# A change to a kernel

A Trainium2 kernel in raw Bass. Each change is traced through the code before it is run; then its result is given, and at the end why.

## The inputs

From the reference program:

~~~python
kernel_name = 'mk_flamingo_gated_d1_seqx_r4_f62d6f'
~~~

The reference program's inputs, by name, type and shape:

~~~text
x: float32 [16, 100, 512]
ctx_2048: float32 [16, 361, 512]
mask_BxS2_bf1: bool [16, 361]
g_xattn: float32 [1]
g_ffn: float32 [1]
L0_xattn_Wq: float32 [512, 512]
L0_xattn_Wk: float32 [512, 128]
L0_xattn_Wv: float32 [512, 128]
L0_xattn_Wo: float32 [512, 512]
L0_ffn_w_gate: float32 [2048, 512]
L0_ffn_w_up: float32 [2048, 512]
L0_ffn_w_down: float32 [512, 2048]
L0_ffn_ln_weight: float32 [2048]
~~~

## The kernel

This version passes the check below. Parts that the changes do not touch are left out, as marked.

~~~python
from contextlib import ExitStack
import concourse.bass as bass
from concourse import mybir
F32 = mybir.dt.float32
F32R = mybir.dt.float32r
BF16 = mybir.dt.bfloat16
U8 = mybir.dt.uint8
U16 = mybir.dt.uint16
ALU = mybir.AluOpType
ACT = mybir.ActivationFunctionType
AX_X = mybir.AxisListType.X
P = 128
B, SQ, D = 16, 100, 512
SK = 361
SKP = SK + 1
CT_BUFS = 3
G, HPG, DH = 4, 4, 32
H = G * HPG
HQ = HPG * SQ
C = D // P
CTW = C * SK + 1
F = 2048
FC = F // P
NJ = F // 512
T = B * SQ
NT, TAIL = T // P, T % P
KT = 121
KT_AT = [0, 120, 240]
KT_USED = [120, 120, 121]
UNITS = len(KT_AT) * G
PAIRS = H // 2
ROWS_S = 3 * DH + 5
ROWS = ROWS_S + 2
XG = 4
WCH = 3 * C
QCH = 1024
QN = WCH * F // QCH
MASKED = float(2 ** 100)
ROUND = float(1.5 * 2 ** 23)
MIDDLE = 2 ** 14
LN_EPS, Q_EPS, RMS_EPS = 1e-5, 1e-5, 1e-6
ABS_EARLY = 5
ABS_AT = {2: 5, 4: 6, 6: 7, 8: 8, 10: 9, 12: 10, 14: 11}
SCORES_AT = {8 + i: (i // 4, 2 * (i % 4)) for i in range(8)}
QK_STEPS = {5: 0, 9: 1, 13: 2}
SLOTS = 4
LATE_SLOT = 3
STORED_K = 2 * SKP * 4
QUANT_BYTES = QCH * 2
NORMALISE_BEHIND = {3: (0, 1), 5: (2,)}
O_TILES = (2, 3, 4, B)
BEHIND = {0: [("t", 2, 4)],
# ... lines 53 to 59 left out
def flamingo_block(nc, x, ctx_t, mask, gates, wq, wk, wv, wo, w_ffn, ln_w, alibi_q, alibi_k, eye, out):
    base = (nc.sbuf_base + 31) // 32 * 32
    place = [base]
    def at(offset, name, shape, dt):
        return nc.alloc_sbuf_tensor_at(name, shape, dt, offset=offset)
    def size(shape, dt):
        n = 2 if dt == BF16 else 4
        for s in shape[1:]:
            n *= s
        return (n + 31) // 32 * 32
    def new(name, shape, dt):
        t = at(place[0], name, shape, dt)
        place[0] += size(shape, dt)
        return t
    def over(start, *specs):
        got = []
        for name, shape, dt in specs:
            got.append(at(start, name, shape, dt))
            start += size(shape, dt)
        return got, start
    ident = new("ident", [P, P], F32)
# ... lines 81 to 118 left out
    (xl0, xl1, xt0), e = over(r_v, ("xl0", [P, C, HQ], F32R), ("xl1", [P, C, HQ], F32R), ("xt0", [SQ, XG, D], F32))
    assert e <= r_c
    (xh0, xt1), r_x = over(r_p, ("xh0", [P, C, HQ], F32R), ("xt1", [SQ, XG, D], F32))
    assert r_x <= end_a
    xh, xl = [xh0, xh1], [xl0, xl1]
    xt = [xt0, xt1]
    nm_q = new("nm_q", [SQ, 2 * H], F32R)
    nm_t = new("nm_t", [2 * H, SQ], F32R)
    row_max = [new(f"row_max{i}", [SQ, H], F32) for i in range(2)]
    inv_sum = new("inv_sum", [P, HQ], F32)
    sum_kept = new("sum_kept", [P, HQ], F32)
    log_sum = new("log_sum", [P, HQ], F32)
    assert place[0] <= nc.sbuf_usable_end
    end_all = place[0]
# ... lines 133 to 156 left out
    def cols(n):
        used[0] += n
        assert used[0] <= small.shape[1]
        return small[:, used[0] - n:used[0]]
# ... lines 161 to 178 left out
    q_scratch = nc.dram_tensor("q_scratch", [B, 2, P, HQ], F32, kind="Internal").ap()
    m_scratch = nc.dram_tensor("m_scratch", [B, SK], F32, kind="Internal").ap()
# ... lines 181 to 183 left out
    with ctx:
        def psum(name, shape):
            return ctx.enter_context(nc.psum_tensor(name, shape, F32))
        def sem(name):
            return ctx.enter_context(nc.semaphore(name))
        bank = [psum(f"bank{i}", [P, 512]) for i in range(4)]
        wide = [psum(f"wide{i}", [P, 2, 512]) for i in range(2)]
# ... lines 191 to 219 left out
        ct_in = [sem(f"ct_in{i}") for i in range(CT_BUFS)]
        cth_ready, ctl_ready = sem("cth_ready"), sem("ctl_ready")
        k_done, v_done, v_ready = sem("k_done"), sem("v_done"), sem("v_ready")
        kh_ready, kl_ready = sem("kh_ready"), sem("kl_ready")
        qk_in = [sem(f"qk_in{i}") for i in range(SLOTS)]
        s_done, s_maxed = sem("s_done"), sem("s_maxed")
        nm_split, nm_turned, nm_ready, nm_in = sem("nm_split"), sem("nm_turned"), sem("nm_ready"), sem("nm_in")
        st_done, exp_done = sem("st_done"), sem("exp_done")
        pv_done, o_ready = sem("pv_done"), sem("o_ready")
        log_ready, inv_ready, newton_step = sem("log_ready"), sem("inv_ready"), sem("newton_step")
        o_copied = sem("o_copied")
        lnw_in = sem("lnw_in")
        halves_in = sem("halves_in")
# ... lines 233 to 252 left out
        def pairs_loop(eng, first, count, step):
            with eng.Fori(0, count // 2) as i:
                for j in range(2):
                    step(i * 2 + (first + j), (first + j) % 2, i + (first + j) // 2)
        def abs_buffer(n):
            return n % 2 if n < ABS_EARLY else 2 + (n - ABS_EARLY) % 2
        def abs_count(n):
            return (n if n < ABS_EARLY else n - ABS_EARLY) // 2 + 1
        def turned_at(b):
            return wide[1][0:2 * H, 0, 400:400 + SQ] if b == 0 else bank[2][0:2 * H, 400:400 + SQ]
        def qk_count(b):
            return 96 * (b // SLOTS + 1)
        def ffn_steps(eng, step):
            for t in range(3):
                step(t, t % 2, t // 2)
            pairs_loop(eng, 3, 6, step)
            for t, rows in ((9, (P, P, P)), (10, (P, P, TAIL)), (11, (P, P, 0))):
                step(t, t % 2, t // 2, *rows)
        block = ctx.enter_context(nc.Block())
        @block.sync
        def _(sp):
            def load_x(s):
                if s >= 2:
                    sp.wait_ge(xt_done, (s - 1) * C)
                sp.dma_start(xt[s % 2][:, :, :], x[s * XG:(s + 1) * XG].rearrange("b q d -> q b d")).then_inc(x_in[s % 2], 16)
# ... lines 278 to 291 left out
            def store_q(s):
                sp.wait_ge(qh_ready, (s + 1) * HPG)
                sp.wait_ge(ql_ready, (s + 1) * HPG)
                for k in range(XG):
                    sp.dma_start(q_scratch[s * XG + k].rearrange("t p n -> p t n"),
                                 qhl[s % 2][:, k, :, :].bitcast(F32)).then_inc(q_stored[s % 2], 16)
            def load_ct(b):
                if b >= CT_BUFS:
                    sp.wait_ge(v_done, b - CT_BUFS + 1)
                    sp.wait_ge(ctl_ready, b - CT_BUFS + 1)
                sp.dma_start(ct[b % CT_BUFS][:, 0:C * SK], ctx_t[b].rearrange("(p c) s -> p (c s)", p=P)).then_inc(ct_in[b % CT_BUFS], 16)
            for s in range(B // XG):
                store_q(s)
                if s == 0:
                    sp.wait_ge(pads_set, 1)
                if s < CT_BUFS:
                    load_ct(s)
            def store_max(b):
                sp.wait_ge(nm_ready, b + 1)
                for part in range(2):
                    sp.dma_start(qs[b % SLOTS][ROWS_S + part:ROWS_S + part + 1, :, :].bitcast(F32).rearrange("p g (h q) -> p (g h) q", h=HPG),
                                 nm_t[H * part:H * part + H, :].bitcast(F32)).then_inc(nm_in, 16)
            def load_qk(b):
                slot = b % SLOTS
                q, n = q_scratch[b:b + 1], "o t (d g) n -> (o t d) g n"
                for rows, src in ((qs[slot][0:2 * DH], q), (qs[slot][2 * DH:3 * DH], q[:, 0:1])):
                    sp.dma_start(rows.bitcast(F32), src.rearrange(n, g=G)).then_inc(qk_in[slot], 16)
                for third, part in enumerate((0, 0, 1)):
                    sp.dma_start(ks[slot][DH * third:DH * (third + 1)].bitcast(F32),
                                 k_all[:, b, part, :].bitcast(F32)).then_inc(qk_in[slot], 16)
                if b == LATE_SLOT:
                    store_max(1)
                    sp.wait_ge(late_set, 2)
                sp.dma_start(ks[slot][100:101, :, 0:SK].bitcast(F32),
                             m_scratch[b:b + 1].rearrange("(o g) n -> o g n", g=1).broadcast_to([1, G, SK])).then_inc(qk_in[slot], 16)
# ... lines 327 to 350 left out
            def load_xb(t, par, rows=P):
                if not (isinstance(t, int) and t < 2):
                    sp.wait_ge(x1_ready, t - 1)
                for r in range(0, P, rows):
                    sp.dma_start(xb[par][r:r + rows, :], x_rows[bass.ds(t * P, rows)]).then_inc(xb_in[par], 16)
# ... lines 356 to 363 left out
            def store_out(t, par, rows=P):
                sp.wait_ge(out_ready, t + 1)
                sp.dma_start(out_rows[bass.ds(t * P, rows)], ob[par][0:rows, :]).then_inc(out_stored[par], 16)
            def turn_y(t, rows=P):
                if not (isinstance(t, int) and t == 0):
                    sp.wait_ge(down_done, t)
                for n in range(2):
                    sp.wait_ge(y_whole[n], t + 1)
                    sp.dma_start_transpose(yq[:, 8 * n:8 * n + 8, 0:rows],
                                           y_int[0:rows, F // 2 * n:F // 2 * (n + 1)]).then_inc(y_turned[n], 16)
            def turn_xq(t, rows=P):
                sp.wait_ge(x_whole, t)
                if t >= 2:
                    sp.wait_ge(gu_done, (t - 1) * NJ)
                sp.dma_start_transpose(xq[t % 2][:, :, 0:rows], x_int[0:rows, :]).then_inc(xq_turned, 16)
            def turn_y_halves():
                sp.wait_ge(halves_whole, 2)
                sp.dma_start_transpose(yq_halves[:, :, :], y_int[:, 0:F // 2]).then_inc(halves_turned, 16)
# ... lines 382 to 402 left out
        def _(pool):
            def passed():
                pool.sem_inc(pool_passed, 1)
            def x_rstd(s, par, turn):
                pool.wait_ge(mv_done, (s + 1) * XG)
                passed()
                nc.gpsimd.tensor_scalar(var_eps[par][0:SQ, :], mv[par][0:SQ, 1:2 * XG:2], LN_EPS, None, ALU.add).then_inc(var_set, 1)
                pool.wait_ge(var_set, s + 1)
                nc.gpsimd.tensor_tensor(rstd[par][0:SQ, :], var_eps[par][0:SQ, :],
                                        minus_half[0:SQ, :].broadcast_to([SQ, XG]), ALU.pow).then_inc(rstd_set, 1)
            pool.wait_ge(consts_set, 1)
            for s in range(B // XG):
                x_rstd(s, s % 2, s // 2)
            def late_rows():
                pool.wait_ge(kl_ready, B)
                pool.wait_ge(nm_split, 4)
                nc.gpsimd.tensor_copy(qs_late[96:101, :, :], qs[0][96:101, :, :]).then_inc(late_set, 1)
                nc.gpsimd.tensor_copy(ks_late[96:103, :, :], ks[0][96:103, :, :]).then_inc(late_set, 1)
                pool.wait_ge(late_set, 2)
            pool.wait_ge(rstd_set, B // XG)
            pool.wait_ge(alibi_set, 6)
            pool.wait_ge(v_done, B - 2)
            def load_quant(n):
                nc.gpsimd.dma_start(quant_in[n % 2][:, :], w_ffn[n // 2, :, n % 2 * QCH:(n % 2 + 1) * QCH]).then_inc(quant_loaded[n % 2], 16)
            def quantise(n):
# ... lines 428 to 430 left out
                pool.wait_ge(quant_step, n * 2 + 1)
                nc.gpsimd.tensor_scalar(buf, buf, ROUND + 1.0, ROUND - 1.0, ALU.min, ALU.max).then_inc(quant_step, 1)
                pool.wait_ge(quant_step, n * 2 + 2)
                b = min((QUANT_BYTES * (n + 1) - 1) // STORED_K, B - 1)
# ... lines 435 to 445 left out
            def ln_rstd(t, rows=P):
                pool.wait_ge(ln_step, t * 2 + 2)
                passed()
                nc.gpsimd.tensor_scalar(f_ve[0:rows], f_mv[0:rows, 1:2], LN_EPS, None, ALU.add).then_inc(f_rstd_set, 1)
                pool.wait_ge(f_rstd_set, t * 2 + 1)
                nc.gpsimd.tensor_tensor(f_rstd[0:rows], f_ve[0:rows], minus_half[0:rows], ALU.pow).then_inc(f_rstd_set, 1)
            def o_low(t, rows=P):
                pool.wait_ge(oh_ready, t + 1)
                for r in range(0, P, rows):
                    op = nc.gpsimd.tensor_tensor(ol[:, :, r:r + rows], o_t[:, :, bass.ds(t * P, rows)], oh[:, :, r:r + rows].bitcast(F32),
                                                 ALU.subtract)
                op.then_inc(ol_ready, 1)
            def weigh(t, par, blocks, rows=P):
                for j in blocks:
                    if j == 0 and not (isinstance(t, int) and t < 2):
                        pool.wait_ge(y_whole[0], t - 1)
                        pool.wait_ge(y_whole[1], t - 1)
                    pool.wait_ge(h_done, t * NJ + (j + 1))
                    c = slice(512 * j, 512 * j + 512)
                    nc.gpsimd.tensor_tensor(z[par][0:rows, c], h[0:rows, c], lnw[0:rows, c], ALU.mult).then_inc(z_done, 1)
            def y_first(t, par, rows=P):
                pool.wait_ge(y_rounded, t * 2 + 1)
                if not (isinstance(t, int) and t == 0):
                    pool.wait_ge(y_turned[0], t * 16)
                passed()
                nc.gpsimd.tensor_scalar(y_int[0:rows, 0:F // 2], z[par][0:rows, 0:F // 2], -ROUND, 1.0, ALU.add, ALU.mult).then_inc(y_whole[0], 1)
            def rms(t, rows=P):
                pool.wait_ge(rms_sum_set, t + 1)
                passed()
                nc.gpsimd.tensor_scalar(f_var[0:rows], f_cc[0:rows], RMS_EPS, None, ALU.add).then_inc(rms_var_set, 1)
                pool.wait_ge(rms_var_set, t + 1)
                nc.gpsimd.tensor_tensor(f_r[0:rows], f_var[0:rows], minus_half[0:rows], ALU.pow).then_inc(rms_set, 1)
            def keep_x1(t, par, turn, rows=P):
                pool.wait_ge(x1_ready, t + 1)
                if not (isinstance(t, int) and t < 2):
                    pool.wait_ge(out_stored[par], turn * 16)
                passed()
                nc.gpsimd.tensor_copy(ob[par][0:rows, :], x1[par][0:rows, :]).then_inc(x1_kept, 1)
# ... lines 484 to 511 left out
        def _(act):
            def copy_high(dst, src, scale=1.0):
                return nc.scalar.activation(dst, src, ACT.Identity, scale=scale)
            def x_high(s):
                for c in range(C):
                    act.wait_ge(xt_done, s * C + (c + 1))
                    if c == 0 and s > 1:
                        act.wait_ge(q_done, (s - 1) * HPG)
                    copy_high(xh[s % 2][:, c, :], bank[c][:, 0:HQ]).then_inc(xh_ready, 1)
            def load_abs(n):
                if n >= 2 and n not in (ABS_EARLY, ABS_EARLY + 1):
                    act.wait_ge(abs_done, n - 1)
                if n in (ABS_EARLY, ABS_EARLY + 1):
                    act.wait_ge(q_stored[n - ABS_EARLY], 16 * (B // 2))
                buf = abs_buffer(n)
                act.dma_start(abs_bufs[buf][:, :], w_ffn[n]).then_inc(abs_loaded[buf], 16)
            def sum_abs(n):
                buf = abs_buffer(n)
                act.wait_ge(abs_loaded[buf], 16 * abs_count(n))
                nc.scalar.activation(abs_bufs[buf][:, :], abs_bufs[buf][:, :], ACT.Abs,
                                     accum_out=w_abs[:, n:n + 1]).then_inc(abs_done, 1)
            def q_high(s, heads):
                for h in heads:
                    act.wait_ge(q_done, s * HPG + (h + 1))
                    if h == 0 and s > 1:
                        act.wait_ge(q_stored[s % 2], 16 * XG * (s // 2))
                    copy_high(qhl[s % 2][:, :, 0, h * SQ:(h + 1) * SQ], bank4[h][:, 0:HQ].rearrange("p (b q) -> p b q", b=XG),
                              scale=float(DH) ** -0.5).then_inc(qh_ready, 1)
            def split_ctx(b):
                act.wait_ge(ct_in[b % CT_BUFS], 16 * (b // CT_BUFS + 1))
                if b >= 2:
                    act.wait_ge(k_done, b - 1)
                copy_high(cth[b % 2][:, :], ct[b % CT_BUFS][:, :]).then_inc(cth_ready, 1)
            act.wait_ge(wq_in, 16)
            copy_high(wq_h[:, :, :], wq_f[:, :, :]).then_inc(wq_high, 1)
            x_high(0)
            act.wait_ge(wkv_in, 32 * C)
            copy_high(wk_h[:, :, :], wk_f[:, :, :]).then_inc(wk_high, 1)
            act.wait_ge(const_in, 80)
            nc.scalar.activation(gate_t, gate_in, ACT.Tanh).then_inc(gate_done, 1)
# ... lines 552 to 568 left out
            def ctx_step(b):
                if b in ABS_AT and ABS_AT[b] + 1 < WCH:
                    load_abs(ABS_AT[b] + 1)
                if b + 1 < B:
                    split_ctx(b + 1)
                act.wait_ge(v_done, b + 1)
                copy_high(v_all[:, b, :], bank[2 + b % 2][0:KT, 0:3 * P]).then_inc(v_ready, 1)
                act.wait_ge(k_done, b + 1)
                copy_high(k_all[:, b, 0, :], bank[b % 2][:, 0:SKP]).then_inc(kh_ready, 1)
                if b == 12:
                    turned_max(0)
                if b in ABS_AT:
                    sum_abs(ABS_AT[b])
                if b == 0:
                    load_abs(ABS_EARLY)
            def exps(b, *units):
                for j in units:
                    act.wait_ge(st_done, b * UNITS + (j + 1))
                    if j % G == 0 and b > 0:
                        act.wait_ge(pv_done, b * 3 - (2 - j // G))
                    nc.scalar.activation(p_t[:, j, :], bank[j % 2][0:KT, 0:HQ], ACT.Exp).then_inc(exp_done, 1)
            def turned_max(b):
                act.wait_ge(nm_turned, b + 1)
                if b > 0:
                    act.wait_ge(nm_in, b * 32)
                copy_high(nm_t[:, :], turned_at(b)).then_inc(nm_ready, 1)
            def keep_pv(b):
                act.wait_ge(pv_done, b * 3 + 3)
                nc.scalar.activation(o_t[:, :, b * SQ:(b + 1) * SQ], bank[2][:, 0:HQ].rearrange("p (h q) -> p h q", h=HPG),
                                     ACT.Identity).then_inc(o_copied, 1)
            def keep_sums(b):
                if b > 0:
                    act.wait_ge(newton_step, b * 2 - 1)
                nc.scalar.activation(sum_kept[:, :], bank[3][:, 0:HQ], ACT.Identity).then_inc(o_copied, 1)
            def log_sums(b):
                act.wait_ge(o_copied, b * 2 + 2)
                if not (isinstance(b, int) and b == 0):
                    act.wait_ge(o_ready, b)
                nc.scalar.activation(log_sum[:, :], sum_kept[:, :], ACT.Ln).then_inc(log_ready, 1)
            def inverse_sums(b):
                act.wait_ge(log_ready, b + 1)
                nc.scalar.activation(inv_sum[:, :], log_sum[:, :], ACT.Exp, scale=-1.0).then_inc(inv_ready, 1)
            def o_high(t, rows=P):
                if isinstance(t, int) and t < 4:
                    act.wait_ge(o_ready, O_TILES[t])
                if not (isinstance(t, int) and t == 0):
                    act.wait_ge(wo_done, t)
                for r in range(0, P, rows):
                    op = copy_high(oh[:, :, r:r + rows], o_t[:, :, bass.ds(t * P, rows)])
                op.then_inc(oh_ready, 1)
            def xq_round(t, rows=P):
                act.wait_ge(scales_ready, t + 1)
                if isinstance(t, int) and t == 1:
                    act.wait_ge(first_turned, 1)
                elif not (isinstance(t, int) and t == 0):
                    act.wait_ge(x_whole, t - 1)
                nc.scalar.activation(xq_f[0:rows, :], xd[0:rows, :], ACT.Identity,
                                     bias=(round_mid if isinstance(t, int) and t == 0 else round_up)[0:rows],
                                     scale=f_s[0:rows]).then_inc(xq_rounded, 1)
            def xq_whole(t, rows=P):
                act.wait_ge(xq_rounded, t + 1)
                if not (isinstance(t, int) and t == 1):
                    act.wait_ge(xq_turned, (t - 1) * 16)
                nc.scalar.activation(x_int[0:rows, :], xq_f[0:rows, :], ACT.Identity, bias=minus_round[0:rows]).then_inc(x_whole, 1)
            def first_out():
                act.wait_ge(first_turned, 1)
                nc.scalar.activation(xq[0][:, :, :], wide[1][:, 0, :].bitcast(U16)[:, 0:C * P].rearrange("p (c n) -> p c n", c=C),
                                     ACT.Identity, bias=minus_mid).then_inc(first_ready, 1)
# ... lines 637 to 657 left out
            def last_attention_step():
                exps(B - 1, 4, 5)
                log_sums(B - 2)
                inverse_sums(B - 2)
                xq_round(0)
                exps(B - 1, 6, 7)
                first_out()
                exps(B - 1, 8, 9, 10, 11)
# ... lines 666 to 676 left out
            def silu(t, par, j, rows=P):
                if j == 0:
                    act.wait_ge(c_ready, t * 3 + 1)
                act.wait_ge(gu_done, t * NJ + (j + 1))
                if not (isinstance(t, int) and t == 0 and j < 2):
                    act.wait_ge(h_done, t * NJ + (j - 1))
                nc.scalar.activation(silu_g[j % 2][0:rows, :], wide[j % 2][0:rows, 0, :], ACT.Silu,
                                     scale=f_cg[par][0:rows]).then_inc(silu_done, 1)
            def square(t, n, rows):
                act.wait_ge(h_done, t * NJ + 2 * (n + 1))
                if not (isinstance(t, int) and t == 0 and n == 0):
                    act.wait_ge(sq_done, t * 2 + n)
                if n == 0 and not (isinstance(t, int) and t == 0):
                    act.wait_ge(rms_sum_set, t)
                nc.scalar.activation(sq_junk[0:rows, :], h[0:rows, F // 2 * n:F // 2 * (n + 1)], ACT.Square,
                                     accum_out=f_ssq[0:rows, n:n + 1]).then_inc(sq_done, 1)
            def y_round(t, par, n, rows=P):
                if n == 0:
                    act.wait_ge(qs_ready, t + 1)
                half = z[par][0:rows, F // 2 * n:F // 2 * (n + 1)]
                nc.scalar.activation(half, half, ACT.Identity, bias=round_up[0:rows],
                                     scale=f_qs[par][0:rows]).then_inc(y_rounded, 1)
            def y_second(t, par, rows=P):
                act.wait_ge(y_rounded, t * 2 + 2)
                if not (isinstance(t, int) and t == 0):
                    act.wait_ge(y_turned[1], t * 16)
                nc.scalar.activation(y_int[0:rows, F // 2:F], z[par][0:rows, F // 2:F], ACT.Identity,
                                     bias=minus_round[0:rows]).then_inc(y_whole[1], 1)
# ... lines 705 to 732 left out
            def square_halves(j):
                act.wait_ge(h_done, NT * NJ + (j + 1))
                if j == 0:
                    act.wait_ge(sq_done, NT * 2)
                    act.wait_ge(rms_sum_set, NT)
                c = slice(512 * j, 512 * j + 512)
                nc.scalar.activation(sq_junk[:, c], h[:, c], ACT.Square, accum_out=f_ssq[:, j:j + 1]).then_inc(half_sums, 1)
# ... lines 740 to 750 left out
        def _(dve):
# ... lines 752 to 761 left out
            def stats_x(s, par):
# ... lines 763 to 768 left out
                for k in range(XG):
                    dve.wait_ge(bn_done, XG * s + k + 1)
                    nc.vector.bn_aggr(mv[par][0:SQ, 2 * k:2 * k + 2], bn6[par][0:SQ, 6 * k:6 * k + 6]).then_inc(mv_done, 1)
            def norm_x(s, par):
                dve.wait_ge(rstd_set, s + 1)
                for k in range(XG):
                    nc.vector.tensor_scalar(xt[par][:, k, :], xt[par][:, k, :], mv[par][0:SQ, 2 * k:2 * k + 1],
                                            rstd[par][0:SQ, k:k + 1], ALU.subtract, ALU.mult).then_inc(xn_ready, 1)
            def x_low(s):
                for c in range(C):
                    dve.wait_ge(xh_ready, s * C + c + 1)
                    nc.vector.tensor_tensor(xl[s % 2][:, c, :], bank[c][:, 0:HQ], xh[s % 2][:, c, :].bitcast(F32), ALU.subtract).then_inc(xl_ready, 1)
            def q_low(s, heads):
                for h in heads:
                    dve.wait_ge(qh_ready, s * HPG + h + 1)
                    nc.vector.scalar_tensor_tensor(
                        out=qhl[s % 2][:, :, 1, h * SQ:(h + 1) * SQ], in0=bank4[h][:, 0:HQ].rearrange("p (b q) -> p b q", b=XG),
                        scalar=float(DH) ** -0.5, in1=qhl[s % 2][:, :, 0, h * SQ:(h + 1) * SQ].bitcast(F32),
                        op0=ALU.mult, op1=ALU.subtract).then_inc(ql_ready, 1)
            def constant_rows(i):
                dve.wait_ge(const_in, 80)
                nc.vector.tensor_copy(qs[i][96:101, :, :], aq_f[96:101, :, :]).then_inc(alibi_set, 1)
                nc.vector.tensor_copy(ks[i][96:103, :, :], ak_f[96:103, :, :]).then_inc(alibi_set, 1)
            def ctx_low(b):
                dve.wait_ge(cth_ready, b + 1)
                nc.vector.tensor_tensor(ctl[b % 2][:, :], ct[b % CT_BUFS][:, :], cth[b % 2][:, :].bitcast(F32), ALU.subtract).then_inc(ctl_ready, 1)
            stats_x(0, 0)
            norm_x(0, 0)
            dve.wait_ge(wq_high, 1)
            nc.vector.tensor_tensor(wq_l[:, :, :], wq_f[:, :, :], wq_h[:, :, :].bitcast(F32), ALU.subtract).then_inc(wq_low, 1)
            x_low(0)
            stats_x(1, 1)
# ... lines 801 to 803 left out
            dve.wait_ge(wk_high, 1)
            nc.vector.tensor_tensor(wk_l[:, :, :], wk_f[:, :, :], wk_h[:, :, :].bitcast(F32), ALU.subtract).then_inc(wk_low, 1)
            for s in range(B // XG):
                q_low(s, (0, 1))
# ... lines 808 to 818 left out
            def ctx_step(b):
                if b + 1 < B:
                    ctx_low(b + 1)
                dve.wait_ge(kh_ready, b + 1)
                nc.vector.tensor_tensor(k_all[:, b, 1, :], bank[b % 2][:, 0:SKP], k_all[:, b, 0, :].bitcast(F32), ALU.subtract).then_inc(kl_ready, 1)
            def weight_sums():
                dve.wait_ge(abs_done, WCH)
                nc.vector.tensor_reduce(w_sum, w_abs.rearrange("p (m c) -> p m c", m=3), AX_X, ALU.add).then_inc(wstat, 1)
            def weight_scales():
                dve.wait_ge(w_total, 1)
                nc.vector.tensor_scalar(w_mean, bank[3][:, 400:403], 1.0 / (D * F), Q_EPS, ALU.mult, ALU.max).then_inc(wstat, 1)
                dve.wait_ge(wstat, 2)
                nc.vector.reciprocal(w_scale, w_mean).then_inc(w_scale_set, 1)
                nc.vector.tensor_scalar(w_g, w_mean[:, 0:1], 1.0 / 127.0, None, ALU.mult).then_inc(wstat, 1)
                nc.vector.tensor_scalar(w_u, w_mean[:, 1:2], 1.0 / 127.0, None, ALU.mult).then_inc(wstat, 1)
                dve.wait_ge(gate_done, 1)
                nc.vector.tensor_scalar(w_dg, w_mean[:, 2:3], gate_t[:, 1:2], 1.0 / 127.0, ALU.mult, ALU.mult).then_inc(wstat, 1)
            def largest_scores(b, u):
                dve.wait_ge(s_done, b * PAIRS + (u + 1))
                nc.vector.tensor_reduce(row_max[b % 2][:, 2 * u:2 * u + 2], wide[u % 2][0:SQ, :, 0:SK], AX_X, ALU.max).then_inc(s_maxed, 1)
            def split_max(b):
                dve.wait_ge(s_maxed, b * PAIRS + PAIRS)
                if b > 0:
                    dve.wait_ge(nm_turned, b)
                nc.vector.tensor_scalar(nm_q[:, 0:H], row_max[b % 2][:, :], -1.0, None, ALU.mult).then_inc(nm_split, 1)
                dve.wait_ge(nm_split, b * 2 + 1)
                nc.vector.scalar_tensor_tensor(out=nm_q[:, H:2 * H], in0=row_max[b % 2][:, :], scalar=-1.0,
                                               in1=nm_q[:, 0:H].bitcast(F32), op0=ALU.mult, op1=ALU.subtract).then_inc(nm_split, 1)
            def normalise(b, step):
                if step == 0:
                    dve.wait_ge(inv_ready, b + 1)
                    nc.vector.tensor_tensor(log_sum[:, :], sum_kept[:, :], inv_sum[:, :], ALU.mult).then_inc(newton_step, 1)
                elif step == 1:
                    dve.wait_ge(newton_step, b * 2 + 1)
                    nc.vector.scalar_tensor_tensor(out=log_sum[:, :], in0=log_sum[:, :], scalar=2.0, in1=inv_sum[:, :],
                                                   op0=ALU.subtract, op1=ALU.mult).then_inc(newton_step, 1)
                else:
                    dve.wait_ge(newton_step, b * 2 + 2)
                    o = o_t[:, :, bass.ds(b * SQ, SQ)]
                    nc.vector.scalar_tensor_tensor(out=o, in0=o, scalar=-1.0, in1=log_sum[:, :].rearrange("p (h q) -> p h q", h=HPG),
                                                   op0=ALU.mult, op1=ALU.mult).then_inc(o_ready, 1)
            for b in range(B):
                if b == B - 1:
                    weight_sums()
                ctx_step(b)
                if b == 1:
                    constant_rows(2)
                if b in SCORES_AT:
                    old, first = SCORES_AT[b]
                    for u in range(first, first + 2):
                        largest_scores(old, u)
                if b == 11:
                    split_max(0)
            def normalise_last():
                dve.wait_ge(o_copied, B * 2)
                nc.vector.reciprocal(inv_sum[:, :], sum_kept[:, :]).then_inc(newton_step, 1)
                dve.wait_ge(newton_step, B * 2 - 1)
                o = o_t[:, :, (B - 1) * SQ:B * SQ]
                nc.vector.tensor_tensor(o, o, inv_sum[:, :].rearrange("p (h q) -> p h q", h=HPG), ALU.mult).then_inc(o_ready, 1)
            split_max(1)
            weight_scales()
            for b in range(2, B):
                for u in range(PAIRS):
                    largest_scores(b, u)
                    if b >= 3:
                        for step in NORMALISE_BEHIND.get(u, ()):
                            normalise(b - 3, step)
                split_max(b)
                if b == 10:
                    dve.wait_ge(wo_high, 1)
                    nc.vector.tensor_tensor(wo_l[:, :, :], wo_f[:, :, :], wo_h[:, :, :].bitcast(F32), ALU.subtract).then_inc(wo_low, 1)
            def residual(t, par, turn, rows=P):
                r = slice(0, rows)
                dve.wait_ge(wo_done, t + 1)
                dve.wait_ge(xb_in[par], turn * 16 + (32 if isinstance(t, int) and t == NT else 16))
                if not (isinstance(t, int) and t < 2):
                    dve.wait_ge(x1_kept, t - 1)
                product = wide[t][:, t, :] if isinstance(t, int) and t < 2 else bank[0][:, :]
                nc.vector.scalar_tensor_tensor(out=x1[par][r, :], in0=product[r, :], scalar=gate_t[r, 0:1], in1=xb[par][r, :],
                                               op0=ALU.mult, op1=ALU.add).then_inc(x1_ready, 1)
            def x1_stats(t, par, rows=P):
                dve.wait_ge(x1_ready, t + 1)
                nc.vector.bn_stats(f_bn[0:rows], x1[par][0:rows, :]).then_inc(ln_step, 1)
            def x1_mean_var(t, rows=P):
                dve.wait_ge(ln_step, t * 2 + 1)
                dve.sem_inc(dve_passed, 1)
                nc.vector.bn_aggr(f_mv[0:rows], f_bn[0:rows]).then_inc(ln_step, 1)
            def center(t, par, rows=P):
                r = slice(0, rows)
                dve.wait_ge(ln_step, t * 2 + 2)
                if not (isinstance(t, int) and t == 0):
                    dve.wait_ge(xq_rounded, t)
                nc.vector.tensor_scalar(xd[r, :], x1[par][r, :], f_mv[r, 0:1], None, ALU.subtract).then_inc(xd_ready, 1)
            def xd_largest(t, rows=P):
                r = slice(0, rows)
                dve.wait_ge(xd_ready, t + 1)
                nc.vector.tensor_reduce(f_am[r], xd[r, :], AX_X, ALU.max, apply_absolute_value=True).then_inc(scale_step, 1)
            def xq_scales(t, par, rows=P):
# ... lines 917 to 921 left out
                nc.vector.reciprocal(f_inv[r], f_amc[r]).then_inc(scale_step, 1)
                nc.vector.tensor_scalar(f_cg[par][r], f_amc[r], w_g[r], None, ALU.mult).then_inc(c_ready, 1)
                dve.wait_ge(scale_step, t * 3 + 3)
                nc.vector.tensor_scalar(f_s[r], f_inv[r], f_rstd[r], 127.0, ALU.mult, ALU.mult).then_inc(scales_ready, 1)
            def h_factors(t, par, rows=P):
                r = slice(0, rows)
                nc.vector.tensor_scalar(f_c[par][r], f_amc[r], w_u[r], None, ALU.mult).then_inc(c_ready, 1)
                dve.wait_ge(c_ready, t * 3 + 2)
                nc.vector.tensor_scalar(f_c2[par][r], f_c[par][r], f_c[par][r], 1.0 / F, ALU.mult, ALU.mult).then_inc(c_ready, 1)
            def by_up(t, j, rows=P):
                r = slice(0, rows)
                dve.wait_ge(silu_done, t * NJ + (j + 1))
                if j == 0 and not (isinstance(t, int) and t == 0):
                    dve.wait_ge(z_done, t * NJ)
                    dve.wait_ge(sq_done, t * 2)
                nc.vector.tensor_tensor(h[r, 512 * j:512 * j + 512], silu_g[j % 2][r, :], wide[j % 2][r, 1, :], ALU.mult).then_inc(h_done, 1)
            def largest(t, par, n, rows=P):
                r = slice(0, rows)
                dve.wait_ge(z_done, t * NJ + 2 * (n + 1))
                nc.vector.tensor_reduce(f_zmax[r, n:n + 1], z[par][r, F // 2 * n:F // 2 * (n + 1)], AX_X, ALU.max,
                                        apply_absolute_value=True).then_inc(zmax_done, 1)
            def mean_square(t, par, rows=P):
                r = slice(0, rows)
                dve.wait_ge(sq_done, t * 2 + 2)
                dve.wait_ge(c_ready, t * 3 + 3)
                nc.vector.tensor_scalar(f_cc[r], f_ssq[r, 0:1], f_ssq[r, 1:2], f_c2[par][r], ALU.add, ALU.mult).then_inc(rms_sum_set, 1)
            def whole_largest(t, rows=P):
                r = slice(0, rows)
                dve.wait_ge(zmax_done, t * 2 + 2)
                nc.vector.tensor_reduce(f_zm[r], f_zmax[r], AX_X, ALU.max).then_inc(rms_step, 1)
            def h_scales(t, par, rows=P):
                r = slice(0, rows)
                n = t * 4
                dve.wait_ge(rms_set, t + 1)
                nc.vector.tensor_scalar(f_f[r], f_r[r], f_c[par][r], None, ALU.mult).then_inc(rms_step, 1)
                dve.wait_ge(rms_step, n + 2)
                nc.vector.tensor_scalar(f_ym[r], f_zm[r], f_f[r], Q_EPS, ALU.mult, ALU.max).then_inc(rms_step, 1)
                dve.wait_ge(rms_step, n + 3)
                nc.vector.reciprocal(f_yi[r], f_ym[r]).then_inc(rms_step, 1)
                nc.vector.tensor_scalar(f_dq[par][r], f_ym[r], w_dg[r], None, ALU.mult).then_inc(dq_ready, 1)
                dve.wait_ge(rms_step, n + 4)
                nc.vector.tensor_scalar(f_qs[par][r], f_yi[r], f_f[r], 127.0, ALU.mult, ALU.mult).then_inc(qs_ready, 1)
            def second_sublayer(t, par, rows=P):
                r = slice(0, rows)
                dve.wait_ge(down_done, t + 1)
                dve.wait_ge(x1_kept, t + 1)
                nc.vector.scalar_tensor_tensor(out=ob[par][r, :], in0=bank[1][r, :], scalar=f_dq[par][r], in1=ob[par][r, :],
                                               op0=ALU.mult, op1=ALU.add).then_inc(out_ready, 1)
# ... lines 970 to 994 left out
                mean_square(t, par, rows)
                largest(t, par, 1, rows)
                whole_largest(t, rows)
                h_scales(t, par, rows)
                if not (isinstance(t, int) and t == 0):
                    second_sublayer(t - 1, 1 - par)
            residual(0, 0, 0)
            x1_stats(0, 0)
            nc.vector.tensor_copy(ident_b[:, :], ident[:, :]).then_inc(ident_set, 1)
            x1_mean_var(0)
            center(0, 0)
            xd_largest(0)
            xq_scales(0, 0)
# ... lines 1008 to 1019 left out
            def weigh_halves(j):
                dve.wait_ge(h_done, NT * NJ + (j + 1))
                if j == 0:
                    dve.wait_ge(halves_in, 32)
                    dve.wait_ge(y_whole[0], NT - 1)
                    dve.wait_ge(y_whole[1], NT - 1)
                c = slice(512 * j, 512 * j + 512)
                nc.vector.tensor_tensor(z[0][:, c], h[:, c], lnw_halves[:, c], ALU.mult).then_inc(z_done, 1)
            def halves_joined():
# ... lines 1029 to 1032 left out
                dve.wait_ge(halves_swapped, 1)
                nc.vector.tensor_tensor(f_ssq[:, 0:1], f_half[:, 0:1], bank[3][:, 0:1], ALU.add).then_inc(half_sums, 1)
                nc.vector.tensor_tensor(f_zm, f_half[:, 1:2], bank[3][:, 1:2], ALU.max).then_inc(rms_step, 1)
                dve.wait_ge(half_sums, 5)
                nc.vector.tensor_scalar(f_cc, f_ssq[:, 0:1], f_c2[0], None, ALU.mult).then_inc(rms_sum_set, 1)
            def round_halves():
                c = slice(512, 1024)
                dve.wait_ge(qs_ready, NT + 1)
                nc.vector.tensor_scalar(z[0][:, c], z[0][:, c], f_qs[0], ROUND, ALU.mult, ALU.add).then_inc(second_rounded, 1)
                dve.wait_ge(second_rounded, 1)
                dve.wait_ge(y_turned[0], NT * 16)
                nc.vector.tensor_scalar(y_int[:, c], z[0][:, c], -ROUND, 1.0, ALU.add, ALU.mult).then_inc(halves_whole, 1)
# ... lines 1045 to 1055 left out
        def _(pe):
            def three_pass(dst, pairs):
                last = len(pairs) * 3 - 1
                n = 0
                for (ah, al), (bh, bl) in pairs:
                    for a, b in ((ah, bh), (al, bh), (ah, bl)):
                        mm = nc.tensor.matmul(dst, a, b, start=(n == 0), stop=(n == last))
                        n += 1
                return mm
            def turn_x(s):
                for c in range(C):
                    for k in range(XG):
                        if c == 0:
                            pe.wait_ge(xn_ready, XG * s + k + 1)
                        if k == 0 and s > 0:
                            pe.wait_ge(xl_ready, C * (s - 1) + c + 1)
                        mm = nc.tensor.transpose(bank[c][:, k * SQ:(k + 1) * SQ], xt[s % 2][:, k, c * P:(c + 1) * P], ident[0:SQ, 0:SQ])
                    mm.then_inc(xt_done, 1)
# ... lines 1074 to 1090 left out
            def ctx_step(b):
                tile = ct[b % CT_BUFS]
                pe.wait_ge(ct_in[b % CT_BUFS], 16 * (b // CT_BUFS + 1))
                if b >= 2:
                    pe.wait_ge(v_ready, b - 1)
                for kt, k0 in enumerate(KT_AT):
                    for c in range(C):
                        mm = nc.tensor.matmul(bank[2 + b % 2][0:KT, kt * P:(kt + 1) * P], tile[:, c * SK + k0:c * SK + k0 + KT],
                                              wv_f[:, c, :], start=(c == 0), stop=(c == C - 1))
                mm.then_inc(v_done, 1)
                pe.wait_ge(ctl_ready, b + 1)
                if b >= 2:
                    pe.wait_ge(kl_ready, b - 1)
                three_pass(bank[b % 2][:, 0:SKP], [((wk_h[:, c, :], wk_l[:, c, :]),
                                                    (cth[b % 2][:, c * SK:c * SK + SKP], ctl[b % 2][:, c * SK:c * SK + SKP]))
                                                   for c in range(C)]).then_inc(k_done, 1)
            def weight_totals():
                pe.wait_ge(wstat, 1)
                pe.wait_ge(v_ready, B)
                nc.tensor.matmul(bank[3][:, 400:403], ones_all[:, :], w_sum, start=True, stop=True).then_inc(w_total, 1)
            def scores(b, u):
                if u == 0:
                    pe.wait_ge(qk_in[b % SLOTS], qk_count(b))
                if b > 0 or u > 1:
                    pe.wait_ge(s_maxed, b * PAIRS + (u - 1))
                if b == 1 and u == 1:
                    pe.wait_ge(nm_ready, 1)
                for k in range(2):
                    g, h = divmod(2 * u + k, HPG)
                    mm = nc.tensor.matmul(wide[u % 2][0:SQ, k, 0:SKP], qs[b % SLOTS][0:ROWS_S, g, h * SQ:(h + 1) * SQ],
                                          ks[b % SLOTS][0:ROWS_S, g, :], start=True, stop=True)
                mm.then_inc(s_done, 1)
            def scores_t(b, j):
                kt, g = divmod(j, G)
                if j == 0:
                    pe.wait_ge(nm_in, b * 32 + 32)
                    if b == 0:
                        pe.wait_ge(v_ready, B)
# ... lines 1129 to 1131 left out
                nc.tensor.matmul(bank[j % 2][0:KT, 0:HQ], ks[b % SLOTS][:, g, KT_AT[kt]:KT_AT[kt] + KT], qs[b % SLOTS][:, g, :],
                                 start=True, stop=True).then_inc(st_done, 1)
            def values_and_sums(b, kt):
                n = KT_USED[kt]
                pe.wait_ge(exp_done, b * UNITS + G * (kt + 1))
                if kt == 0:
                    pe.wait_ge(nm_ready, min(b + 2, B))
                    if b > 0:
                        pe.wait_ge(o_copied, b * 2)
                for g in range(G):
                    nc.tensor.matmul(bank[2][32 * g:32 * g + 32, 0:HQ], v_all[0:n, b, kt * P + DH * g:kt * P + DH * (g + 1)],
                                     p_t[0:n, kt * G + g, :], start=(kt == 0), stop=(kt == 2), tile_position=(0, 32 * g))
                for g in range(G):
                    mm = nc.tensor.matmul(bank[3][32 * g:32 * g + 32, 0:HQ], ones_keys[0:n, :], p_t[0:n, kt * G + g, :],
                                          start=(kt == 0), stop=(kt == 2), tile_position=(0, 32 * g))
                mm.then_inc(pv_done, 1)
            def turn_maxima(b):
                pe.wait_ge(nm_split, b * 2 + 2)
                if b >= 2:
                    pe.wait_ge(o_copied, (b - 2) * 2 + 1)
                nc.tensor.transpose(turned_at(b), nm_q[:, :].bitcast(F32), ident[0:SQ, 0:SQ]).then_inc(nm_turned, 1)
            def behind(b, u):
                for kind, old, n in BEHIND[u]:
                    if not 0 <= b - old < B:
                        continue
                    if kind == "t":
                        scores_t(b - old, n)
                    elif kind == "pv":
                        values_and_sums(b - old, n)
                    elif b > old:
                        turn_maxima(b - old)
# ... lines 1163 to 1180 left out
            def attention_out(t, rows=P):
                pe.wait_ge(ol_ready, t + 1)
                if isinstance(t, int) and t == 0:
                    pe.wait_ge(wo_low, 1)
                    pe.wait_ge(s_maxed, B * PAIRS)
                elif isinstance(t, int) and t == 1:
                    pe.wait_ge(s_maxed, B * PAIRS)
                else:
                    pe.wait_ge(x1_ready, t)
                dst = wide[t][:, t, :] if isinstance(t, int) and t < 2 else bank[0][:, :]
                three_pass(dst[0:rows, :], [((oh[:, h, 0:rows], ol[:, h, 0:rows]), (wo_h[:, h, :], wo_l[:, h, :]))
                                                for h in range(HPG)]).then_inc(wo_done, 1)
            def first_turn_xq():
                pe.wait_ge(xq_rounded, 1)
                pe.wait_ge(nm_ready, B)
                pe.wait_ge(ident_set, 1)
                dst = wide[1][:, 0, :].bitcast(BF16)
                low = xq_f[:, :].bitcast(BF16)
                for c in range(C):
                    mm = nc.tensor.transpose(dst[:, c * P:(c + 1) * P], low[:, 2 * c * P:2 * (c + 1) * P:2], ident_b[:, :])
                mm.then_inc(first_turned, 1)
# ... lines 1202 to 1270 left out
            def swap_halves():
                pe.wait_ge(half_sums, 4)
                for i in range(2):
                    mm = nc.tensor.matmul(bank[3][64 * i:64 * i + 64, 0:2], ident[:, 64 - 64 * i:128 - 64 * i], f_half[:, 0:2],
                                          start=True, stop=True, tile_position=(0, 64 * i))
                mm.then_inc(halves_swapped, 1)
# ... lines 1277 to 1295 left out
    def high(a):
        return (a.view(np.uint32) & np.uint32(0xFFFFF000)).view(np.float32)
# ... lines 1298 to 1306 left out
def kernel(x, ctx_2048, mask_BxS2_bf1, g_xattn, g_ffn, L0_xattn_Wq, L0_xattn_Wk, L0_xattn_Wv, L0_xattn_Wo,
# ... lines 1308 to 1312 left out
    def by_chunk(w):
        return np.asarray(w).reshape(-1, P, w.shape[-1]).transpose(1, 0, 2)
# ... lines 1315 to 1330 left out
    args = {name: nc.dram_tensor(name, a.shape, mybir.dt.from_np(a.dtype), kind="ExternalInput").ap()
            for name, a in given.items()}
    out = nc.dram_tensor("out", (B, SQ, D), F32, kind="ExternalOutput").ap()
# ... lines 1334 to 1337 left out
~~~

## The check

Each version is built for the chip and then run in the instruction-level simulator with its race detector on. The run must end, and the outputs must be finite and agree with the reference within bounds. A version can fail by a data race, a semaphore race, a deadlock, NaN or inf, wrong values, a read of memory that it has not written, or a refusal by the build. The simulator fills memory that was never written with NaN and refuses most reads of bytes that still belong to an earlier tile. The race detector takes semaphore waits and drains, with what follows from them, as order. Queue order serves between TensorE's matmuls and transposes, except in the row-tile case below; on another engine it does not order a compute instruction's write after an earlier compute instruction's read, whatever the distance. It also counts as data races, when nothing orders them, two engines on one PSUM bank and 32-partition quadrant, reads included; two matmuls from different row tiles of one tiling mode into one bank and quadrant; and two Pool instructions in which different Q7 cores both read or both write the same 16 partitions, the cores being counted from each operand's start partition. A wait on an engine's compute instruction covers its earlier compute instructions. Most reads of SBUF or PSUM bytes last written under another tensor's name are refused, padding included.

## Change 1, to the kernel above

~~~diff
--- before.py
+++ after.py
@@ -122,8 +122,8 @@
     assert r_x <= end_a
     xh, xl = [xh0, xh1], [xl0, xl1]
     xt = [xt0, xt1]
-    nm_q = new("nm_q", [SQ, 2 * H], F32R)
-    nm_t = new("nm_t", [2 * H, SQ], F32R)
+    nm_h = new("nm_h", [H, SQ], F32R)
+    nm_l = new("nm_l", [H, SQ], F32R)
     row_max = [new(f"row_max{i}", [SQ, H], F32) for i in range(2)]
     inv_sum = new("inv_sum", [P, HQ], F32)
     sum_kept = new("sum_kept", [P, HQ], F32)
@@ -223,7 +223,7 @@
         kh_ready, kl_ready = sem("kh_ready"), sem("kl_ready")
         qk_in = [sem(f"qk_in{i}") for i in range(SLOTS)]
         s_done, s_maxed = sem("s_done"), sem("s_maxed")
-        nm_split, nm_turned, nm_ready, nm_in = sem("nm_split"), sem("nm_turned"), sem("nm_ready"), sem("nm_in")
+        nm_turned, nm_high, nm_low, nm_in = sem("nm_turned"), sem("nm_high"), sem("nm_low"), sem("nm_in")
         st_done, exp_done = sem("st_done"), sem("exp_done")
         pv_done, o_ready = sem("pv_done"), sem("o_ready")
         log_ready, inv_ready, newton_step = sem("log_ready"), sem("inv_ready"), sem("newton_step")
@@ -259,7 +259,7 @@
         def abs_count(n):
             return (n if n < ABS_EARLY else n - ABS_EARLY) // 2 + 1
         def turned_at(b):
-            return wide[1][0:2 * H, 0, 400:400 + SQ] if b == 0 else bank[2][0:2 * H, 400:400 + SQ]
+            return wide[1][0:H, 0, 400:400 + SQ] if b == 0 else bank[2][0:H, 400:400 + SQ]
         def qk_count(b):
             return 96 * (b // SLOTS + 1)
         def ffn_steps(eng, step):
@@ -307,10 +307,10 @@
                 if s < CT_BUFS:
                     load_ct(s)
             def store_max(b):
-                sp.wait_ge(nm_ready, b + 1)
-                for part in range(2):
+                for part, (split, nm) in enumerate(((nm_high, nm_h), (nm_low, nm_l))):
+                    sp.wait_ge(split, b + 1)
                     sp.dma_start(qs[b % SLOTS][ROWS_S + part:ROWS_S + part + 1, :, :].bitcast(F32).rearrange("p g (h q) -> p (g h) q", h=HPG),
-                                 nm_t[H * part:H * part + H, :].bitcast(F32)).then_inc(nm_in, 16)
+                                 nm[:, :].bitcast(F32)).then_inc(nm_in, 16)
             def load_qk(b):
                 slot = b % SLOTS
                 q, n = q_scratch[b:b + 1], "o t (d g) n -> (o t d) g n"
@@ -415,7 +415,6 @@
                 x_rstd(s, s % 2, s // 2)
             def late_rows():
                 pool.wait_ge(kl_ready, B)
-                pool.wait_ge(nm_split, 4)
                 nc.gpsimd.tensor_copy(qs_late[96:101, :, :], qs[0][96:101, :, :]).then_inc(late_set, 1)
                 nc.gpsimd.tensor_copy(ks_late[96:103, :, :], ks[0][96:103, :, :]).then_inc(late_set, 1)
                 pool.wait_ge(late_set, 2)
@@ -591,7 +590,7 @@
                 act.wait_ge(nm_turned, b + 1)
                 if b > 0:
                     act.wait_ge(nm_in, b * 32)
-                copy_high(nm_t[:, :], turned_at(b)).then_inc(nm_ready, 1)
+                copy_high(nm_h[:, :], turned_at(b), scale=-1.0).then_inc(nm_high, 1)
             def keep_pv(b):
                 act.wait_ge(pv_done, b * 3 + 3)
                 nc.scalar.activation(o_t[:, :, b * SQ:(b + 1) * SQ], bank[2][:, 0:HQ].rearrange("p (h q) -> p h q", h=HPG),
@@ -835,15 +834,15 @@
                 nc.vector.tensor_scalar(w_dg, w_mean[:, 2:3], gate_t[:, 1:2], 1.0 / 127.0, ALU.mult, ALU.mult).then_inc(wstat, 1)
             def largest_scores(b, u):
                 dve.wait_ge(s_done, b * PAIRS + (u + 1))
+                if b >= 2 and u == 0:
+                    dve.wait_ge(nm_turned, b - 1)
                 nc.vector.tensor_reduce(row_max[b % 2][:, 2 * u:2 * u + 2], wide[u % 2][0:SQ, :, 0:SK], AX_X, ALU.max).then_inc(s_maxed, 1)
-            def split_max(b):
-                dve.wait_ge(s_maxed, b * PAIRS + PAIRS)
+            def low_max(b):
+                dve.wait_ge(nm_high, b + 1)
                 if b > 0:
-                    dve.wait_ge(nm_turned, b)
-                nc.vector.tensor_scalar(nm_q[:, 0:H], row_max[b % 2][:, :], -1.0, None, ALU.mult).then_inc(nm_split, 1)
-                dve.wait_ge(nm_split, b * 2 + 1)
-                nc.vector.scalar_tensor_tensor(out=nm_q[:, H:2 * H], in0=row_max[b % 2][:, :], scalar=-1.0,
-                                               in1=nm_q[:, 0:H].bitcast(F32), op0=ALU.mult, op1=ALU.subtract).then_inc(nm_split, 1)
+                    dve.wait_ge(nm_in, b * 32)
+                nc.vector.scalar_tensor_tensor(out=nm_l[:, :], in0=turned_at(b), scalar=-1.0, in1=nm_h[:, :].bitcast(F32),
+                                               op0=ALU.mult, op1=ALU.subtract).then_inc(nm_low, 1)
             def normalise(b, step):
                 if step == 0:
                     dve.wait_ge(inv_ready, b + 1)
@@ -863,27 +862,27 @@
                 ctx_step(b)
                 if b == 1:
                     constant_rows(2)
+                if b == 12:
+                    low_max(0)
                 if b in SCORES_AT:
                     old, first = SCORES_AT[b]
                     for u in range(first, first + 2):
                         largest_scores(old, u)
-                if b == 11:
-                    split_max(0)
             def normalise_last():
                 dve.wait_ge(o_copied, B * 2)
                 nc.vector.reciprocal(inv_sum[:, :], sum_kept[:, :]).then_inc(newton_step, 1)
                 dve.wait_ge(newton_step, B * 2 - 1)
                 o = o_t[:, :, (B - 1) * SQ:B * SQ]
                 nc.vector.tensor_tensor(o, o, inv_sum[:, :].rearrange("p (h q) -> p h q", h=HPG), ALU.mult).then_inc(o_ready, 1)
-            split_max(1)
             weight_scales()
             for b in range(2, B):
                 for u in range(PAIRS):
                     largest_scores(b, u)
+                    if u == 2:
+                        low_max(b - 1)
                     if b >= 3:
                         for step in NORMALISE_BEHIND.get(u, ()):
                             normalise(b - 3, step)
-                split_max(b)
                 if b == 10:
                     dve.wait_ge(wo_high, 1)
                     nc.vector.tensor_tensor(wo_l[:, :, :], wo_f[:, :, :], wo_h[:, :, :].bitcast(F32), ALU.subtract).then_inc(wo_low, 1)
@@ -998,6 +997,7 @@
                 h_scales(t, par, rows)
                 if not (isinstance(t, int) and t == 0):
                     second_sublayer(t - 1, 1 - par)
+            low_max(B - 1)
             residual(0, 0, 0)
             x1_stats(0, 0)
             nc.vector.tensor_copy(ident_b[:, :], ident[:, :]).then_inc(ident_set, 1)
@@ -1114,7 +1114,7 @@
                 if b > 0 or u > 1:
                     pe.wait_ge(s_maxed, b * PAIRS + (u - 1))
                 if b == 1 and u == 1:
-                    pe.wait_ge(nm_ready, 1)
+                    pe.wait_ge(nm_low, 1)
                 for k in range(2):
                     g, h = divmod(2 * u + k, HPG)
                     mm = nc.tensor.matmul(wide[u % 2][0:SQ, k, 0:SKP], qs[b % SLOTS][0:ROWS_S, g, h * SQ:(h + 1) * SQ],
@@ -1135,7 +1135,7 @@
                 n = KT_USED[kt]
                 pe.wait_ge(exp_done, b * UNITS + G * (kt + 1))
                 if kt == 0:
-                    pe.wait_ge(nm_ready, min(b + 2, B))
+                    pe.wait_ge(nm_low, min(b + 2, B))
                     if b > 0:
                         pe.wait_ge(o_copied, b * 2)
                 for g in range(G):
@@ -1146,10 +1146,12 @@
                                           start=(kt == 0), stop=(kt == 2), tile_position=(0, 32 * g))
                 mm.then_inc(pv_done, 1)
             def turn_maxima(b):
-                pe.wait_ge(nm_split, b * 2 + 2)
+                pe.wait_ge(s_maxed, b * PAIRS + PAIRS)
+                if b >= 1:
+                    pe.wait_ge(nm_low, b)
                 if b >= 2:
                     pe.wait_ge(o_copied, (b - 2) * 2 + 1)
-                nc.tensor.transpose(turned_at(b), nm_q[:, :].bitcast(F32), ident[0:SQ, 0:SQ]).then_inc(nm_turned, 1)
+                nc.tensor.transpose(turned_at(b), row_max[b % 2][:, :], ident[0:SQ, 0:SQ]).then_inc(nm_turned, 1)
             def behind(b, u):
                 for kind, old, n in BEHIND[u]:
                     if not 0 <= b - old < B:
@@ -1192,7 +1194,7 @@
                                                 for h in range(HPG)]).then_inc(wo_done, 1)
             def first_turn_xq():
                 pe.wait_ge(xq_rounded, 1)
-                pe.wait_ge(nm_ready, B)
+                pe.wait_ge(nm_low, B)
                 pe.wait_ge(ident_set, 1)
                 dst = wide[1][:, 0, :].bitcast(BF16)
                 low = xq_f[:, :].bitcast(BF16)
~~~

### Trace

1. The hunks in order.
 - SBUF: `nm_q` [100,32] and `nm_t` [32,100] become `nm_h` and `nm_l`, [16,100] each, F32R.
 - Semaphores: `nm_split` and `nm_ready` become `nm_high` and `nm_low`.
 - `turned_at`: 16 rows instead of 32, still columns 400:500 of `wide[1]` bank 0 (b=0) or `bank[2]`.
 - `store_max`: one wait and one DMA for each of `nm_h`, `nm_l`.
 - `late_rows`: loses `nm_split >= 4`.
 - `turned_max` (ACT): writes `nm_h` with scale -1 and increments `nm_high`.
 - `largest_scores`: gains `nm_turned >= b-1` at u=0, b>=2.
 - `split_max` is replaced by `low_max`, which reads PSUM and writes `nm_l`.
 - DVE calls: `low_max(0)` at context step 12, `low_max(b-1)` after u==2, `low_max(B-1)` before `residual(0,0,0)`.
 - PE: `scores`, `values_and_sums` and `first_turn_xq` wait on `nm_low`. `turn_maxima` waits on `s_maxed` and `nm_low` and transposes `row_max[b % 2]`.

2. Shapes and space. The old pair took 128+416 bytes per partition and the new pair takes 416+416, so growth is 288 bytes; the total cannot be formed from the printed lines. The transpose takes [100,16] fp32 with `ident[0:SQ, 0:SQ]` and gives [16,100] fp32, which fits the bank (columns 400..499 of 512). `low_max` has one PSUM input and one SBUF input, both from partition 0. The Trainium skill's PSUM page allows VectorE at most one PSUM tensor input, so this is legal. The `nm_l` output goes to SBUF.

3. Values. `copy_high(nm_h[:, :], turned_at(b), scale=-1.0)` stores the rounded -max; `low_max` computes -max - high. The former code produced the same two parts before the transpose. Each store sends 16x100 values to one row of `qs`, with high to row 101 and low to row 102, the same layout as `nm_t` rows 0:16 and 16:32.

4. Can `row_max` be overwritten before PE reads it? There are two buffers. `largest_scores(2,0)` waits `nm_turned >= 1`, meaning turn(0) is done. For b=9 it waits 8, turn(7), the last user of buffer 1. For b=15 it waits 14, turn(13). Later u's follow on the same engine behind that wait. The other direction: `turn_maxima(b)` waits `s_maxed >= 8b+8`, e.g. 8, 80, 128, which covers all eight writes of the row.

5. Reuse of `nm_h` and `nm_l`. `turned_max(b)` waits `nm_in >= 32b` and `low_max(b)` waits the same. Could the high DMA of batch b meet the DVE wait for 32b by mistake? That DMA is issued after `nm_high >= b+1`, and ACT produced that only after 32b had been reached, so 32b comes solely from batches 0..b-1. PE's `b*32 + 32` needs both DMAs of b, and batch b+1's first DMA cannot start until ACT has seen that same total. The counts are unambiguous.

6. PSUM `bank[2]`, quadrant 0: accesses are the PE transpose(b), ACT turned, DVE low, PE values(b-1), and ACT keep_pv(b-1).
 - Low follows `nm_high`, so ACT and DVE do not read together.
 - `values_and_sums(b-1,0)` waits `nm_low >= b+1`, after low(b); keep_pv(b-1) follows those values.
 - Transpose(b+1) waits `nm_low >= b+1`.
 - Transpose(b) waits `o_copied >= 2(b-2)+1`, so keep_pv(b-2) has finished.
 - For b=14, `min(b + 2, B)` is 16, which is low(15).

 The transpose's clearing of the written bits, which the skill's PSUM page gives per bank and quadrant, falls between keep_pv(b-2) and values(b-1,0), with no group open.

7. `wide[1]` bank 0 for b=0. Transpose(0) waits `s_maxed >= 8`, so DVE's read (0,7) is past. ACT reads, then low(0) after `nm_high >= 1`. PE's next write there is `scores(1,1)`, which waits `nm_low >= 1`. DVE's next read there is (1,1), behind that matmul.

8. The removed `nm_split >= 4` in `late_rows`. What did it order? Pool reads `ks[0][96:103]`, whose row 100 is filled by the mask DMA. `kl_ready >= 16` remains. DVE's context step 15 follows `largest_scores(0,0)` of step 8, which waited `s_done` of `scores(0,0)`, which waited `qk_in[0] >= 96`. So the load is still ordered first. The bytes under `qs_late` and `ks_late` are placed in left-out lines. `kl_ready` 16 covers k_done 16, the V copies (before the K copy on ACT), `abs_done` 12, and DVE work through scores (1,5). The old wait added only (1,6), (1,7) and the split. The later rewrite of `ks[0]` row 100 by `load_qk(4)` comes behind SP's `late_set` wait in `load_qk(3)`.

9. Deadlock at context step 12. DVE now waits for `nm_high` 1 after `ctx_low(13)` and the low half of K 12. ACT's `turned_max(0)` comes after its K copy 12. PE's K part of step 14 needs `ctl_ready` 15, hence ACT's step 13, so in the passing version turn(0) already precedes it. `scores(1,1)` also follows the turn. Nothing printed before turn(0) needs DVE beyond `low_max(0)`.

10. Deadlock in the main loop. Low(b-1) sits after (b,2), so the `s_maxed` waits of `scores(b,0..4)` are met without it: `scores(b,4)` needs s_maxed 8b+3, i.e. (b,2). `scores(b,5)` needs (b,3), behind low(b-1). Turn(b-1) must therefore be issued before `scores(b,5)`. Conversely, values(b-2,0) waits `nm_low >= b`, so it must come after `scores(b,2)`. At b=2 the numbers are s_done 19 and nm_low 2. The `BEHIND` table past its first entry and `attention_step` are left out, so these positions cannot be read. `("t", 2, 4)` at u=0 shows units 0..3 of the previous batch being issued late in the preceding step. They need `nm_in` from that step's turn, which places the turn early. Of batch 2's scores, SP's `store_max(1)` in `load_qk(3)` needs only scores(2,0..2), whose loads come before it.

11. The tail. `low_max(15)` precedes `residual(0)`. It needs turn(15): s_maxed 128, nm_low 15 (from step 15) and o_copied 27. `keep_sums(13)` needs newton_step 25, from normalise(12,0) in step 15. ACT's `xq_round(0)` needs DVE's later scales, but it follows `exps(15,4,5)`, which need `nm_in` 512 and hence `turned_max(15)` before it. No cycle appears in the printed lines.

12. Weighing. Every moved read has a closing wait. The riskiest new access is DVE's read of `bank[2]` in `low_max`; it is closed by `pe.wait_ge(nm_low, min(b + 2, B))` together with `dve.wait_ge(nm_high, b + 1)`. The residual risk is a slot cycle through the unseen PE schedule around u=2..4. The forecast is that the version passes.

Verdict before the run: it passes the check (chance of passing: 75 in 100).

### Result

The version passed the check. It also gave the right result on a Trainium2 chip.

## Why change 1 passed

A near version deadlocked:

~~~text
DeadlockException: Deadlock detected!
simulate(): machine quiescent with 23 timeline(s) still parked — deadlock:
  core 0 I-1373: parked on SemWait { wait: SyncWait { sync_type: semaphore, id: 156, ant_name: Some("v_done"), wait_mode: sem_ge_imm, wait_value: Some(14), wait_reg: None }, receive_overhead_ns: 8 }
  core 0 I-256: parked on SemWait { wait: SyncWait { sync_type: semaphore, id: 168, ant_name: Some("nm_low"), wait_mode: sem_ge_imm, wait_value: Some(1), wait_reg: None }, receive_overhead_ns: 0 }
[cut]
~~~

From that version to this one:

~~~diff
--- before.py
+++ after.py
@@ -863,10 +863,10 @@
                 if b == 1:
                     constant_rows(2)
+                if b == 12:
+                    low_max(0)
                 if b in SCORES_AT:
                     old, first = SCORES_AT[b]
                     for u in range(first, first + 2):
                         largest_scores(old, u)
-                if b == 12:
-                    low_max(0)
             def normalise_last():
                 dve.wait_ge(o_copied, B * 2)
~~~

The tightest place is context step 12 on VectorE. `SCORES_AT` maps 12 to (1, 0), so that step also runs `largest_scores(1, 0)` and `largest_scores(1, 1)`. The latter waits for `s_done` >= 10, which only `scores(1, 1)` on TensorE supplies. `scores(1, 1)` first executes `pe.wait_ge(nm_low, 1)`, because its matmul writes columns 0:362 of `wide[1]` bank 0, the bank from which `turned_at(0)` (columns 400:500) is still to be read. `nm_low` reaches 1 only through `low_max(0)`.

The passing version calls `low_max(0)` before the `SCORES_AT` block. It needs only `nm_high` 1, from ScalarE's `turned_max(0)`, and `turn_maxima(0)` needs just `s_maxed` >= 8, reached in step 11.

The near version placed `low_max(0)` after the two reductions. VectorE would then wait on TensorE and TensorE on VectorE. Its message shows I-256 parked on `nm_low` >= 1, the value and semaphore of that TensorE wait and also of `store_max(0)` on the sync engine, so the line alone does not tell which engine it is; either way `low_max(0)` never ran. The VectorE wait on `s_done` is not among the printed lines; it follows from the code order above. The wait on `v_done` >= 14 follows from TensorE stopping; it fits ScalarE's step 13 or Pool's `pool.wait_ge(v_done, B - 2)`.

The rule comes from the code: instructions queued behind an unmet wait on one engine cannot supply that wait. The chip run is reported as right; no chip run of the near version is shown.

The trace in hindsight. Step 7 holds the deciding facts: `scores(1,1)` waits `nm_low` >= 1, and VectorE's read (1,1) comes behind that matmul. Step 9 looks for a deadlock at context step 12 but tests only the path up to `turn(0)`; it does not say that `low_max(0)` must stand before `largest_scores(1, 1)` in the same step. The trace then named the `bank[2]` read as riskiest, so its reasons cover the real danger only in part. Step 10 rested on the unseen `BEHIND` entries and `attention_step`, and inferred an early turn from `("t", 2, 4)`, a guess. The pass settles that doubt for the simulated run: no cycle around u=2 to 4.

To carry over. When a step that releases a PSUM bank moves to an engine that also reduces the bank's next contents, check that the release comes before the first reduction whose matmul waits on it, in that engine's program order.
